# A change to a kernel

A Trainium2 kernel in raw Bass. Each change is traced through the code before it is run; then its result is given, and at the end why.

## The inputs

The reference program's inputs, by name, type and shape:

~~~text
x: float32 [16, 256, 128]
ctx_1024: float32 [16, 64, 128]
fside_BxSxS2_0: float32 [16, 256, 64]
mask_BxS2_ik0: int32 [16, 64]
mask_1x1xSxS2_ik0: int32 [1, 1, 256, 64]
mask_SxS2_bk1: bool [256, 64]
mask_BxS2_bf0: bool [16, 64]
g_xattn: float32 [4]
g_ffn: float32 [4]
L0_xattn_Wq_w: float32 [128, 128]
L0_xattn_Wq_b: float32 [128]
L0_xattn_Wk_w: float32 [128, 128]
L0_xattn_Wk_b: float32 [128]
L0_xattn_Wv_w: float32 [128, 128]
L0_xattn_Wv_b: float32 [128]
L0_xattn_Wo_w: float32 [128, 128]
L0_xattn_Wo_b: float32 [128]
L0_ffn_gate_w: float32 [8, 128]
L0_ffn_W1: float32 [8, 128, 512]
L0_ffn_b1: float32 [8, 512]
L0_ffn_W2: float32 [8, 512, 128]
L0_ffn_b2: float32 [8, 128]
L0_ffn_sW1: float32 [128, 512]
L0_ffn_sb1: float32 [512]
L0_ffn_sW2: float32 [512, 128]
L0_ffn_sb2: float32 [128]
L1_xattn_w_q: float32 [128, 128]
L1_xattn_b_q: float32 [128]
L1_xattn_w_k: float32 [128, 128]
L1_xattn_b_k: float32 [128]
L1_xattn_w_v: float32 [128, 128]
L1_xattn_b_v: float32 [128]
L1_xattn_w_o: float32 [128, 128]
L1_xattn_b_o: float32 [128]
L1_ffn_weight: float32 [128, 128]
L2_xattn_Wq: float32 [128, 128]
L2_xattn_bq: float32 [128]
L2_xattn_Wk: float32 [128, 128]
L2_xattn_bk: float32 [128]
L2_xattn_Wv: float32 [128, 128]
L2_xattn_bv: float32 [128]
L2_xattn_Wo: float32 [128, 128]
L2_xattn_bo: float32 [128]
L2_ffn_w_gate: float32 [128, 16]
L2_ffn_w_noise: float32 [128, 16]
L2_ffn_W1: float32 [16, 128, 256]
L2_ffn_b1: float32 [16, 256]
L2_ffn_W2: float32 [16, 256, 128]
L2_ffn_b2: float32 [16, 128]
L3_xattn_Wq: float32 [128, 128]
L3_xattn_bq: float32 [128]
L3_xattn_Wk: float32 [128, 128]
L3_xattn_bk: float32 [128]
L3_xattn_Wv: float32 [128, 128]
L3_xattn_bv: float32 [128]
L3_xattn_Wo: float32 [128, 128]
L3_xattn_bo: float32 [128]
L3_ffn_switch_w: float32 [128, 8]
L3_ffn_switch_b: float32 [8]
L3_ffn_w1: float32 [8, 128, 512]
L3_ffn_b1: float32 [8, 512]
L3_ffn_w2: float32 [8, 512, 128]
L3_ffn_b2: float32 [8, 128]
~~~

## The kernel

This version passes the check below. Parts that the changes do not touch are left out, as marked.

~~~python
from contextlib import ExitStack
import numpy as np
import concourse.bass as bass
from concourse import mybir
ALU = mybir.AluOpType
ACT = mybir.ActivationFunctionType
AXX = mybir.AxisListType.X
AXXY = mybir.AxisListType.XY
F32 = mybir.dt.float32
I32 = mybir.dt.int32
U32 = mybir.dt.uint32
U8 = mybir.dt.uint8
P = 128
B, S, SK, D = 16, 256, 64, 128
NH, DK = 16, 8
NT = B * S // P
CH = 4
NC = NT // CH
CT = CH * P
QT = S // P
GH = 4
NG = NH // GH
NP = NH // 2
LAYERS = 4
E0, F0 = 8, 512
CHOICES = (2, 1)
HT = NT // 2
# ... lines 28 to 32 left out
ZW = D + 4
# ... lines 34 to 40 left out
NV = 2 * DK + 2
VW = B * NP * NV
# ... lines 43 to 48 left out
        self.sem, self.base = sem, base
    def __call__(self, value):
        return self.sem, self.base + value
class Stage:
    def __init__(self, std=None, xn=None, xt=None, xnT=None, xs=None, kept=None, xa=None, ctx=None, kraw=None, vraw=None, kv=None, qp=None, qT=None, kblk=None, vblk=None, scores=None, mx=None, sub=None,
                 t=None, pT=None, o=None, attnT=None, y=None, x=None, esc=None, esum=None, erec=None, prob=None,
                 added=None, up=None, act=None, dup=None, dact=None, dy=None, copied=None, xgt=None, xgT=None, ye=None, ix=None):
        self.std, self.xn, self.xt, self.xnT, self.xs, self.kept, self.xa = std, xn, xt, xnT, xs, kept, xa
        self.ctx, self.kraw, self.vraw, self.kv, self.qp, self.qT, self.kblk, self.vblk = ctx, kraw, vraw, kv, qp, qT, kblk, vblk
        self.scores, self.mx, self.sub, self.t, self.pT, self.o = scores, mx, sub, t, pT, o
        self.esc, self.esum, self.erec, self.prob, self.added = esc, esum, erec, prob, added
        self.attnT, self.y, self.x = attnT, y, x
        self.up, self.act = up, act
        self.dup, self.dact, self.dy, self.copied, self.xgt, self.xgT, self.ye, self.ix = dup, dact, dy, copied, xgt, xgT, ye, ix
# ... lines 63 to 69 stand in the diff
    ctx = ExitStack()
    with ctx:
        def sb(name, shape, dt=F32):
            return ctx.enter_context(nc.sbuf_tensor(name, shape, dt))
        def pb(name, shape=(P, 512)):
            return ctx.enter_context(nc.psum_tensor(name, list(shape), F32))
        def sem(name):
            return ctx.enter_context(nc.semaphore(name))
        x = sb("x", [P, NT, D])
        xnT = sb("xnT", [P, NT * P])
        ctxz = sb("ctxz", [P, (2 * B + 1) * SK])
        ident = sb("ident", [P, P])
        hmask = sb("hmask", [P, GH, SK])
        wat = sb("wat", [P, LAYERS, 4, D])
        bqk = sb("bqk", [P, LAYERS, 2])
        bvh = sb("bvh", [P, D])
        bvc = sb("bvc", [P, LAYERS - 1])
        bx = sb("bx", [P, LAYERS - 1, D])
        bkm = sb("bkm", [P, LAYERS - 1, GH])
# ... lines 89 to 94 stand in the diff
        bias2 = sb("bias2", [P, QT, SK])
        bias3 = sb("bias3", [P, B, QT, SK])
        mk1 = bias3[:, 0:B // 2].rearrange("p b t k -> p (b t k)").bitcast(I32).rearrange("p (b k) -> p b k", b=B)
        mk2 = sb("mk2", [P, QT, SK], I32)
# ... lines 99 to 117 left out
        mean = sb("mean", [P, NT])
        vr = sb("vr", [P, 4, NT])
        xn = sb("xn", [P, 2, CH, D])
        xrows = sb("xrows", [P, NT, D])
        qTs = sb("qTs", [P, 2, S])
        kblk = sb("kblk", [P, 2, GH, SK])
        vblk = sb("vblk", [P, 2, NP, 4 * DK])
        ring = sb("ring", [P, NS, NH * SK])
        sbs, sp = ring[:, 0:2], ring[:, 2:6]
        pT = sb("pT", [P, 2, NP, P])
        mx = sb("mx", [P, 4, SK])
        kraw = sb("kraw", [P, 2, SK])
        vraw = sb("vraw", [P, 2, D])
        rden = sb("rden", [P, 2, SK])
        attnT = sb("attnT", [P, 2, P])
        hT = sp.rearrange("p j n -> p (j n)").rearrange("p (s f n) -> p s f n", s=2, f=F0 // P)
        wcopy = sp.rearrange("p j (w f n) -> p j w f n", w=2, f=F0 // P)
# ... lines 135 to 141 stand in the diff
        xgT = sbs[:, 1, :].rearrange("p (s n) -> p s n", s=2)
        hs = pT[:, 0].rearrange("p a q -> p (a q)").rearrange("p (s f n) -> p s f n", s=2, f=F0 // P)
        yb = pT[:, 1].rearrange("p a q -> p (a q)").rearrange("p (s n) -> p s n", s=2)
        pen1, pkp = (xrows[:, k * NT // 4:(k + 1) * NT // 4, :].rearrange("p t d -> p (t d)").rearrange("p (b k) -> p b k", b=B) for k in range(2))
# ... lines 146 to 157 left out
        rows = sb("rows", [P, NT * 2], I32)
# ... lines 159 to 161 left out
        iota8 = sb("iota8", [P, E0])
# ... lines 163 to 190 left out
        bvs = rden[:].rearrange("p s k -> p (s k)")
        psS = pb("psS", (P, NG, 512))
        psT = pb("psT")
        psM = pb("psM")
# ... lines 195 to 201 stand in the diff
        ln = stages("ln", LN_STEPS, len(LN_PLACE))
        LN = {n: Stage(**ln[k]) for n, k in LN_PLACE.items()}
        AT = [Stage(**stages("att", ATT_STEPS, 1)[0])]
        FF = [Stage(**stages(f"ffn{n}", dict.fromkeys(names.split(), 0), 1)[0])
              for n, names in enumerate((FFN_NAMES, "", "", FFN_NAMES))]
        s_stat = sem("stats")
        s_rn = sem("rstd_steps")
        s_setup = sem("setup")
        s_pen = sem("penalties")
        s_tg = sem("tanh_gates")
# ... lines 212 to 216 left out
        s_ont, s_onT, s_y, s_res = sem("heads_turned"), sem("heads_kept"), sem("projected"), sem("attention_added")
        s_qp, s_qT, s_s, s_kv = sem("queries"), sem("queries_kept"), sem("scores"), sem("keys_values_kept")
        s_first, s_part, s_bn1, s_bnq, s_bnf = sem("first_inverse_stds"), sem("half_chunks_combined"), sem("stats_after_experts"), sem("stats_for_queries"), sem("stats_for_ffn")
# ... lines 220 to 225 stand in the diff
        s_one = sem("value_ones_preset")
        s_four = sem("four_setup")
        s_rt = [sem("route0")]
# ... lines 229 to 233 left out
        s_sc, s_xl, s_st, s_ga = ([[sem(f"{name}{r}_{s}") for s in range(2)] for r in range(2)]
# ... lines 235 to 253 left out
        def moe_sync(sp_):
            q, n = FF[0], GROUPS[0] // 2
            def load(h, g, s, first):
                if not first:
                    sp_.wait_ge(*q.xgt(h * n + g - 1))
                sp_.dma_start(xg[:, s].rearrange("p (t d) -> p t d", t=CH), sorted_x[h][bass.ds(g * CT, CT), :].rearrange("(t p) d -> p t d", p=P)).then_inc(s_xl[0][s], 16)
            def store(h, g, s, size=CH):
                sp_.wait_ge(*q.ye(h * n + g + 1))
                sp_.dma_start(sorted_y[h][bass.ds(g * CT, size * P), :].rearrange("(t p) d -> p t d", p=P), yb[:, s, 0:size * P].rearrange("p (t d) -> p t d", t=size)).then_inc(s_st[0][s], 16)
            for h in range(2):
                sp_.wait_ge(s_sc[0][h], CHOICES[0] * HT * 16)
# ... lines 265 to 277 left out
        def last_moe_sync(sp_):
            q, n = FF[3], GROUPS[1] // 2
            def load(g):
                if g > 1:
                    sp_.wait_ge(*q.xgt(g - 1))
                sp_.dma_start(xg[:, g % 2].rearrange("p (t d) -> p t d", t=CH),
                              sorted_z[g // n][g % n * CT:(g % n + 1) * CT, 0:D].rearrange("(t p) d -> p t d", p=P)).then_inc(s_xl[1][g % 2], 16)
            def tokens_of(h):
                sp_.dma_start(ids[:, h, :], sorted_z[h][0:HALF[1] * P, D:D + 1].bitcast(I32).rearrange("(t p) o -> p (t o)", p=P), allow_slow_non_contiguous=True).then_inc(s_ids[h], 16)
            def outputs_of(h):
                for k in range(YS):
                    sp_.wait_ge(s_ys[k], scattered(k, (h + 1) * n))
                for cc in range(NC // 2):
                    sp_.dma_start(fetched[:, h * HT + cc * CH:h * HT + (cc + 1) * CH, :],
                                  token_y[h][cc * CT:(cc + 1) * CT, :].rearrange("(t p) d -> p t d", p=P)).then_inc(s_yl[cc], 16)
            for h in range(2):
                sp_.wait_ge(s_sc[1][h], HT * 16)
# ... lines 295 to 298 left out
                    load(h * n + g)
                    if h and g == 3:
                        outputs_of(0)
# ... lines 302 to 322 stand in the diff
            sp_.dma_start(tri[:], ins["tri"]).then_inc(ld["const"], 16)
            sp_.dma_start(first_row[:], ins["first_row"].partition_broadcast(P)).then_inc(ld["const"], 16)
            sp_.dma_start(tile_no[:], ins["tile_no"].partition_broadcast(1)).then_inc(ld["const"], 16)
            sp_.dma_start(b2[:], ins["b20"].partition_broadcast(P)).then_inc(ld["ffn0"], 16)
            for e in range(E0 + 1):
                sp_.dma_start(w1[:, e], ins["w10"][e]).then_inc(ld["ffn0"], 16)
                sp_.dma_start(w2[:, e], ins["w20"][e].rearrange("(c p) h -> p c h", p=P)).then_inc(ld["ffn0"], 16)
            sp_.dma_start(mk1, ins["mk1"].partition_broadcast(P)).then_inc(ld["mask"], 16)
            sp_.dma_start(mk2[:], ins["mk2"].rearrange("(t p) k -> p t k", p=P)).then_inc(ld["mask"], 16)
            sp_.dma_start(mk3[:], ins["mk3"].rearrange("(t p) k -> p t k", p=P)).then_inc(ld["mask"], 16)
            sp_.dma_start(kp3[:], ins["kp3"].partition_broadcast(P)).then_inc(ld["mask"], 16)
            sp_.dma_start(bias1[:], ins["bias1"].rearrange("b (t p) k -> p b t k", p=P)).then_inc(ld["mask"], 16)
            sp_.dma_start(token[:], ins["token"]).then_inc(ld["blank"], 16)
            for h in range(2):
                sp_.dma_start(sorted_z[h], ins["blank"]).then_inc(ld["blank"], 16)
            sp_.dma_start(wq4[:], ins["wq4"]).then_inc(ld["ffn1"], 16)
            for e in range(E2):
                sp_.dma_start(w21[:, e], ins["w12"][e]).then_inc(ld["ffn2"], 16)
                sp_.dma_start(w22[:, e], ins["w22"][e].rearrange("(c p) h -> p c h", p=P)).then_inc(ld["ffn2"], 16)
            sp_.dma_start(b21[:], ins["b21"]).then_inc(ld["ffn2"], 16)
            sp_.dma_start(b22[:], ins["b22"].partition_broadcast(P)).then_inc(ld["ffn2"], 16)
            sp_.wait_ge(s_setup, 2)
            with sp_.Fori(0, ROWS // CT) as g:
                for h in range(2):
                    sp_.dma_start(sorted_x[h][bass.ds(g * CT, CT), :].rearrange("(t p) d -> p t d", p=P), zeros.rearrange("p (t d) -> p t d", t=CH)).then_inc(ld["zero"], 16)
            if LAST > 1:
                moe_sync(sp_)
            if LAST > 7:
                sp_.wait_ge(s_pv, 2 * B * QT)
                for e in range(E0):
                    sp_.dma_start(w1[:, e], ins["w13"][e]).then_inc(ld["ffn3"], 16)
                    sp_.dma_start(w2[:, e], ins["w23"][e].rearrange("(c p) h -> p c h", p=P)).then_inc(ld["ffn3"], 16)
                sp_.dma_start(b2[:, 0:E0], ins["b23"].partition_broadcast(P)).then_inc(ld["ffn3"], 16)
                last_moe_sync(sp_)
            for c0, c1 in ((0, NC // 2), (NC // 2, NC // 2 + 2), (NC // 2 + 2, NC - 1), (NC - 1, NC)):
                sp_.wait_ge(*FF[3].x(c1))
                sp_.dma_start(out[c0 * CT:c1 * CT].rearrange("(t p) d -> p t d", p=P), x[:, c0 * CH:c1 * CH, :]).then_inc(s_out, 16)
            sp_.wait_ge(s_out, 4 * 16)
        def statistics(n, tile, count):
            for t in range(count):
                nc.vector.bn_stats(st[:, bass.ds(tile + t, 1), :], x[:, bass.ds(tile + t, 1), :]).then_inc(s_bn1 if n == 2 else s_stat, 1)
# ... lines 364 to 372 stand in the diff
            done = [RN_STEPS * LN_PLACE[n]]
            def step(op):
                done[0] += 1
                op.then_inc(s_rn, 1)
                dve.wait_ge(s_rn, done[0])
# ... lines 378 to 385 left out
            step(nc.vector.reciprocal(y, a))
            step(nc.vector.tensor_tensor(b_, y, y, ALU.mult))
            step(nc.vector.tensor_tensor(b_, b_, v, ALU.mult))
# ... lines 389 to 456 stand in the diff
        def spread_at(k):
            return (k - 6) // 4 if k % 4 == 2 and k > 5 else None
        def normed_at(k):
            return (k - 7) // 4 if k % 4 == 3 and k > 6 else None
        def turned_at(k):
            return (k - 8) // 4 if k % 4 == 0 and k > 7 else None
# ... lines 463 to 474 left out
        def turn_chunk(pe, c):
            pe.wait_ge(s_nr, c + 1)
            if c:
                pe.wait_ge(s_nk, c)
            for t in range(CH):
                mm = nc.tensor.transpose(psT[:, t * P:(t + 1) * P], xrows[:, c * CH + t, :], ident[:])
            mm.then_inc(s_nt, 1)
        def keep_chunk(act, c):
            act.wait_ge(s_nt, c + 1)
            nc.scalar.activation(xnT[:, c * CT:(c + 1) * CT], psT[:, :], ACT.Copy).then_inc(s_nk, 1)
        def router_logits(pe, c):
            pe.wait_ge(s_nk, c + 1)
            for t in range(c * CH, (c + 1) * CH):
                mm = nc.tensor.matmul(psM[:, t * E0:(t + 1) * E0], xnT[:, t * P:(t + 1) * P], gw[:, 0, :], start=True, stop=True)
            mm.then_inc(s_lg[0], 1)
        def known(k, low, high=NT + 2):
            return k is None or low <= k < high
        def att_tensor(pe, l):
            q = AT[l]
            def queries(b):
                nc.tensor.matmul(psM[:, 0:S], wat[:, l, 0, :], xnT[:, bass.ds(b * S, S)], start=True, stop=True).then_inc(q.qp.sem, 1)
            def keys_values(b, s):
                nc.tensor.matmul(psM[:, S:S + SK], wat[:, l, 1, :], ctxz[:, bass.ds(b * 2 * SK + SK, SK)], start=True, stop=True)
                for h in range(2):
                    at = S + SK + h * D // 2
                    mm = nc.tensor.matmul(psM[:, at:at + D // 2], ctxz[:, b * 2 * SK + (1 - h) * SK:b * 2 * SK + (3 - h) * SK],
                                          wat[:, l, 2, h * D // 2:(h + 1) * D // 2], start=True, stop=True)
                mm.then_inc(q.kv.sem, 1)
# ... lines 503 to 505 left out
            def scores(b, s, first):
                if not first:
                    pe.wait_ge(*q.sub(2 * b))
                if not isinstance(b, int) or b > 1:
                    keep_clock(psS[:, 0, 0:P], 4)
                pe.wait_ge(*q.qT(b + 1))
                pe.wait_ge(*q.kblk(b + 1))
                for g in range(NG):
                    r = slice(32 * g, 32 * g + 32)
                    for qt in range(QT):
                        mm = nc.tensor.matmul(psS[:, g, qt * 256:qt * 256 + 256], qTs[r, s, qt * P:(qt + 1) * P],
                                              kblk[r, s, :, :].rearrange("p h k -> p (h k)"), start=True, stop=True)
                mm.then_inc(q.scores.sem, 1)
            def transpose_rows(u, j, h, first):
                if not first:
# ... lines 521 to 527 stand in the diff
                for g in (2 * h, 2 * h + 1):
                    for pp in range(2):
                        a = 2 * g + pp
                        mm = nc.tensor.matmul(psO[32 * g:32 * g + 32, qt, 0:P], vblk[:, s, a, :], pT[:, qt, a, :],
# ... lines 532 to 534 left out
            def unit(u, b, s, qt, k):
                j = 2 * s + qt
                last_s = s if qt else 1 - s
                if turned_at(k - 1) is not None:
                    pe.wait_ge(s_nk, turned_at(k - 1) + 1)
                if known(k, 1, NT):
                    pe.wait_ge(*q.pT(2 * u))
                    keep_clock(psT[:, 0:P], 3)
                if known(k, 0, NT):
                    pe.wait_ge(*q.prob(u + 1))
                    transpose_rows(u, j, 0, k == 0)
                if qt == 0 and known(k, 0, NT - 2 * QT):
                    pe.wait_ge(*q.vraw(b + 2))
                    pe.wait_ge(*q.qT(b + 2))
                    keys_values(b + 2, s)
                    queries(b + 2)
                if known(k, 1, NT + 1):
                    if known(k, 3):
                        pe.wait_ge(*q.x(u - 2))
                    pe.wait_ge(*q.vblk(b + qt))
                    times_values(u - 1, last_s, 1 - qt, 0)
                if known(k, 0, NT):
                    transpose_rows(u, j, 1, False)
                if known(k, 1, NT + 1):
# ... lines 559 to 591 stand in the diff
            q = AT[l]
            def evac_queries(b, s):
                act.wait_ge(*q.qp(b + 1))
                nc.scalar.activation(qTs[:, s, :], psM[:, 0:S], ACT.Identity, bias=bqk[:, l, 0:1]).then_inc(q.qT.sem, 1)
            def evac_keys_values(b, s, first):
                act.wait_ge(*q.kv(b + 1))
                nc.scalar.activation(kraw[:, s, :], psM[:, S:S + SK], ACT.Identity, bias=bqk[:, l, 1:2]).then_inc(q.kraw.sem, 1)
                if not first:
                    act.wait_ge(*q.vblk(b - 1))
                nc.scalar.activation(vraw[:, s, :], psM[:, S + SK:S + SK + D], ACT.Copy).then_inc(q.vraw.sem, 1)
            def exp_rows(u, j):
                act.wait_ge(*q.sub(u + 1))
                nc.scalar.activation(sp[:, j, :], sp[:, j, :], ACT.Exp).then_inc(q.esc.sem, 1)
            def evac_rows(u, qt, h):
                act.wait_ge(*q.t(2 * u + h + 1))
                nc.scalar.activation(pT[:, qt, 4 * h:4 * h + 4, :].rearrange("p a q -> p (a q)"), psT[:, :], ACT.Copy).then_inc(q.pT.sem, 1)
            def unit(u, b, s, qt, k):
# ... lines 609 to 615 left out
                if turned_at(k) is not None:
                    keep_chunk(act, turned_at(k))
                if known(k, 0, NT - 3):
# ... lines 619 to 632 stand in the diff
            units(unit, 0)
            keep_chunk(act, NC - 2)
        def att_vector(dve, l):
            q = AT[l]
            def score_rows(u, b, j, first, early):
                qt = j % 2
                src = psS[:, :, qt * 256:(qt + 1) * 256]
                dve.wait_ge(*q.scores(b + 1))
                nc.vector.tensor_reduce(mx[:, j, :], src.rearrange("p g (h k) -> p k g h", h=GH), AXXY, ALU.max).then_inc(q.mx.sem, 1)
# ... lines 642 to 668 stand in the diff
                j = 2 * s + qt
                if known(k, 0, NT - 3):
                    score_rows(u + 3, b + 1 + qt, (j + 3) % 4, False, not known(k, 1))
# ... lines 672 to 678 stand in the diff
                    dve.wait_ge(*q.x(u - 1))
                    statistics(1, u - 2, 1)
            dve.wait_ge(s_tg, 1)
            for v in range(3):
                score_rows(v, v // QT, v, v < 2, True)
# ... lines 684 to 689 stand in the diff
                pool.wait_ge(*q.kraw(b + 1))
                if not early:
                    pool.wait_ge(*q.scores(b - 1))
                nc.gpsimd.tensor_tensor(kblk[:, s, :, :], kraw[:, s, :].rearrange("p (a k) -> p a k", a=1).broadcast_to([P, GH, SK]),
                                        hmask[:, :, :], ALU.mult).then_inc(q.kblk.sem, 1)
            def values(b, s, early):
                pool.wait_ge(*q.vraw(b + 1))
                if not early:
                    pool.wait_ge(*q.o(2 * b - 2))
                for pp in range(2):
                    op = nc.gpsimd.tensor_tensor(
                        vblk[:, s, :, :].rearrange("k (g e) c -> k g e c", e=2)[:, :, pp, 2 * DK * pp:2 * DK * (pp + 1)].rearrange("k g (h d) -> k g h d", h=2),
                        vraw[:, s, :].rearrange("k (h g e d) -> k g h e d", h=2, g=NG, e=2)[:, :, :, pp, :],
# ... lines 703 to 712 stand in the diff
                    keys(b + 2, s, False)
                if qt == 1 and known(k, 0, NT - QT):
                    values(b + 1, 1 - s, not known(k, 2))
                if known(k, 0, NT - 2):
                    scale(u + 2, (j + 2) % 4)
                if spread_at(k) is not None:
                    spread_chunk(pool, spread_at(k))
# ... lines 720 to 725 stand in the diff
        steps = [0]
        def step(op):
            steps[0] += 1
# ... lines 729 to 743 left out
        def route_vector(dve, added):
# ... lines 745 to 772 left out
            ps = psT[:, :].rearrange("p (w h t e) -> p w h t e", w=2, h=2, e=E0)
# ... lines 774 to 777 left out
            src = 0
            for d in (1, 2, 4, 8):
                step(nc.vector.tensor_tensor(upto[:, 1 - src, :, h:], upto[:, src, :, h:], upto[:, src, :, h - d:h + HT - d], ALU.add))
                src = 1 - src
# ... lines 782 to 837 left out
        def route_parts(dve, h):
# ... lines 839 to 846 left out
            hh, g, src = HT // 2, E0 // 2, 0
            ps = psB[:, 0:2 * HT * E0].rearrange("p (w t e) -> p w t e", w=2, e=E0)
# ... lines 849 to 859 left out
            def rank():
                src = 0
# ... lines 862 to 865 left out
                for d in (1, 2, 4, 8):
                    step(nc.vector.tensor_tensor(upto[:, 1 - src, hh:], upto[:, src, hh:], upto[:, src, hh - d:hh + HT - d], ALU.add))
                    src = 1 - src
# ... lines 869 to 955 left out
        def shared_sum(dve, c):
            q = FF[0]
            dve.wait_ge(*q.dy(c + 1))
            xt = x[:, c * CH:(c + 1) * CH, :].rearrange("p a d -> p (a d)")
# ... lines 960 to 1032 left out
        def combine(dve, r, h, cc):
# ... lines 1034 to 1036 left out
            for n in range(nch):
                if n:
                    dve.wait_ge(*q.ix(c + 1))
                for t in range(CH):
                    xt = x[:, bass.ds(c * CH + t, 1), :].rearrange("p a d -> p (a d)")
# ... lines 1042 to 1140 left out
        def fetch(pool, r, c, part):
# ... lines 1142 to 1147 left out
            at = c * nt % NT
# ... lines 1149 to 1155 left out
        def moe_gpsimd(pool, r):
# ... lines 1157 to 1161 left out
            for t in range(NT):
                for m in range(CHOICES[0]):
                    at = t * CHOICES[0] + m
# ... lines 1165 to 1206 left out
        def setup_tensor(pe):
            pe.wait_ge(s_tw, 1)
            for l in range(1, LAYERS):
                at = psM[:, l * D:(l + 1) * D]
# ... lines 1211 to 1213 left out
        def setup_vector(dve):
# ... lines 1215 to 1221 left out
            at = 2 * (LAYERS - 1) + 1
# ... lines 1223 to 1246 left out
        def fetch_at(n):
            many = {-1: 3, 0: 3, 1: 3, 2: 3, 3: 3, 4: 3, 5: 2, 6: 2, 7: 2}
            first = sum(many[k] for k in many if k < n)
# ... lines 1250 to 1314 left out
        def vals(l, b, p):
            at = (b * NP + p) * NV
# ... lines 1317 to 1326 left out
        def stream_tensor(pe):
# ... lines 1328 to 1356 left out
            def queries(n):
                pe.wait_ge(s_free, turn["query", n // 2] + 1)
                if n > AHEAD + 2:
                    pe.wait_ge(s_res, n - AHEAD - 2)
                nc.tensor.matmul(psY[:, 0:S], wat[:, layer(n), 0, :], xq[n // 2 % 2][:, n % 2 * S:n % 2 * S + S], start=True, stop=True).then_inc(s_qp, 1)
            def scores(n):
                pe.wait_ge(s_qT, n + 1)
                pe.wait_ge(s_free, turn["keys", layer(n), n % B // 8] + 1)
                if n:
                    pe.wait_ge(s_add, 2 * n)
                if up_at(n - AHEAD) is not None:
                    pe.wait_ge(s_relu, 4 * (up_at(n - AHEAD) + 1))
                kb = keysof(layer(n))
                for qt in range(QT):
                    for g in range(NG):
                        r = slice(32 * g, 32 * g + 32)
                        mm = nc.tensor.matmul(psS[:, g, qt * 256:qt * 256 + 256], qTs[r, n % 2, qt * P:(qt + 1) * P],
                                              kb[r, n % B].rearrange("p j k -> p (j k)"), start=True, stop=True)
                mm.then_inc(s_s, 1)
# ... lines 1376 to 1384 left out
            def weigh_values(u):
# ... lines 1386 to 1392 left out
                for half in range(2):
                    for r in range(4):
                        p = 4 * half + r
                        at = (QT * qt + half) * P
# ... lines 1397 to 1494 left out
        def stream_scalar(act):
            def keep_keys(l, h):
                act.wait_ge(s_full, turn["keys", l, h] + 1)
                for j in range(GH):
                    op = nc.scalar.activation(keysof(l)[:, h * 8:h * 8 + 8, j, :], psB.rearrange("p (b k) -> p b k", b=8), ACT.Identity,
                                              bias=bkm[:, l - 1, j:j + 1], scale=hmask[:, j, 0:1])
                op.then_inc(s_free, 1)
            def keep_values(l, g):
                act.wait_ge(s_full, turn["values", l, g] + 1)
                at = valsZ[l][:, 0:VW].rearrange("p (b a c) -> p b a c", b=B, c=NV)[:, g * 4:(g + 1) * 4]
# ... lines 1505 to 1531 left out
            def normalise(use):
                c, m, k = use[1] % NC, normed[use], place[use]
                if m > 1:
                    act.wait_ge(s_full, turn[[v for v in normed if normed[v] == m - 2][0]] + 1)
                to = normed_rows(use)
                if precomputed(*use):
                    act.wait_ge(s_first, 1)
                    scale, bias = lnr0[:, c], lnb0[:, c]
                else:
                    act.wait_ge(s_rstd, inverse[use] + 1)
                    scale, bias = lnr[:, k], lnb[:, k]
                for t in range(CH):
                    op = nc.scalar.activation(to[:, t, :], x[:, c * CH + t, :], ACT.Identity, bias=bias[:, t:t + 1], scale=scale[:, t:t + 1])
                op.then_inc(s_xn, 1)
# ... lines 1546 to 1591 left out
        def stream_vector(dve):
            def add_bias(u):
# ... lines 1594 to 1598 left out
                bias = bias2[:, qt, :] if l == 2 else (bias1 if l == 1 else bias3)[:, b, qt, :]
# ... lines 1600 to 1616 left out
            def add_attention(n):
# ... lines 1618 to 1620 left out
                xt = x[:, QT * b:QT * b + QT, :].rearrange("p a d -> p (a d)")
# ... lines 1622 to 1645 left out
            def add_ternary(c):
                use = turn["ternary", c]
                dve.wait_ge(s_full, use + 1)
                xt = x[:, CH * c:CH * c + CH, :].rearrange("p a d -> p (a d)")
# ... lines 1650 to 1652 left out
            def add_four(i):
# ... lines 1654 to 1656 left out
                xt = x[:, CH * c:CH * c + CH, :].rearrange("p a d -> p (a d)")
# ... lines 1658 to 1662 left out
            for keep in (valsA, valsB):
                nc.vector.memset(keep[:, VW:VW + 32 - NV], 0.0)
                nc.vector.tensor_copy(keep[:, 0:VW].rearrange("p (a c) -> p a c", c=NV)[:, :, 2 * DK:NV],
                                      sel[:, :].rearrange("p e -> p () e").broadcast_to([P, B * NP, 2])).then_inc(s_one, 1)
            dve.wait_ge(s_pen, 8)
            choose, rank, place_rows, gates = route_parts(dve, 0)
            for n in range(FIRST, NB + 4):
# ... lines 1670 to 1689 left out
                if n == RANK_AT - 2:
                    dve.wait_ge(ld["blank"], 3 * 16)
# ... lines 1692 to 1704 left out
        def stream_gpsimd(pool):
            def shift(u):
                pool.wait_ge(s_max, u + 1)
                rows_ = ring[:, u % NS, :].rearrange("p (h k) -> p h k", k=SK)
                nc.gpsimd.tensor_tensor(rows_, rows_, mx[:, u % 4, 0:NH].rearrange("p h -> p h ()").broadcast_to([P, NH, SK]), ALU.subtract).then_inc(s_shift, 1)
# ... lines 1710 to 1715 left out
            def add_row(use, row, done):
                c = use[1]
                pool.wait_ge(s_xn, normed[use] + 1)
                xt = x[:, c % NC * CH:c % NC * CH + CH, :]
                nc.gpsimd.tensor_tensor(xt, xt, row.rearrange("p d -> p () d").broadcast_to([P, CH, D]), ALU.add).then_inc(done, 1)
# ... lines 1721 to 1723 left out
            for n in range(FIRST, FINAL):
# ... lines 1725 to 1742 left out
                for c, m in fetch_at(n):
                    fetch(pool, 0, c, range(m, m + 1))
                if scatter_at(n) is not None:
# ... lines 1746 to 1754 stand in the diff
        @block.scalar
        def _(act):
            act.wait_ge(ld["gate"], 16)
# ... lines 1758 to 1763 stand in the diff
            gates_scalar(act, 1)
        @block.vector
        def _(dve):
            nc.vector.memset(ones1[:], 1.0)
# ... lines 1768 to 1774 left out
            nc.vector.memset(lnh0[:], -0.5)
            nc.vector.memset(sel[:], 0.0)
            nc.vector.memset(vblk[:], 0.0).then_inc(s_setup, 1)
# ... lines 1778 to 1787 stand in the diff
            tern_prepare_vector(dve)
            shared_sum(dve, 4)
            setup_vector(dve)
            for c in range(5, NC):
                shared_sum(dve, c)
            moe_vector(dve, 0)
            moe_vector(dve, 1, *stream_vector(dve))
# ... lines 1795 to 1802 stand in the diff
            stream_gpsimd(pool)
            last_experts_gpsimd(pool)
def kernel(**inputs):
# ... lines 1806 to 1808 left out
    T = lambda w: np.ascontiguousarray(np.swapaxes(w, -1, -2))
    att = [("L0_xattn_W{}_w", "L0_xattn_W{}_b"), ("L1_xattn_w_{}", "L1_xattn_b_{}"),
           ("L2_xattn_W{}", "L2_xattn_b{}"), ("L3_xattn_W{}", "L3_xattn_b{}")]
    col = lambda b: b.reshape(b.shape[:-1] + (-1, P))
    by_half = lambda w: np.ascontiguousarray(np.swapaxes(w.reshape(w.shape[:-1] + (NP, 2, DK)), -3, -2)).reshape(w.shape)
# ... lines 1814 to 1818 left out
    blank = np.zeros((ROWS3, ZW), np.float32)
    blank[:, D] = (HT * P + np.arange(ROWS3)).astype(np.int32).view(np.float32)
    data = {
        "x": a["x"].reshape(B * S, D),
        "ctxz": spaced,
# ... lines 1824 to 1831 stand in the diff
        "g": np.concatenate([a["g_xattn"], a["g_ffn"]]),
        "gw": np.ascontiguousarray(np.stack([T(a["L0_ffn_gate_w"]), a["L3_ffn_switch_w"]]).transpose(1, 0, 2)),
        "swb": a["L3_ffn_switch_b"],
        "b1": np.ascontiguousarray(np.stack([col(np.concatenate([a["L0_ffn_b1"], a["L0_ffn_sb1"][None]])),
# ... lines 1836 to 1859 left out
    ins = {k: nc.dram_tensor(k + "_dram", v.shape, mybir.dt.from_np(v.dtype), kind="ExternalInput").ap() for k, v in data.items()}
# ... lines 1861 to 1867 left out
~~~

## The check

Each version is built for the chip and then run in the instruction-level simulator with its race detector on. The run must end, and the outputs must be finite and agree with the reference within bounds. A version can fail by a data race, a semaphore race, a deadlock, NaN or inf, wrong values, a read of memory that it has not written, or a refusal by the build. The simulator fills memory that was never written with NaN and refuses most reads of bytes that still belong to an earlier tile. The race detector takes semaphore waits and drains, with what follows from them, as order. Queue order serves between TensorE's matmuls and transposes, except in the row-tile case below; on another engine it does not order a compute instruction's write after an earlier compute instruction's read, whatever the distance. It also counts as data races, when nothing orders them, two engines on one PSUM bank and 32-partition quadrant, reads included; two matmuls from different row tiles of one tiling mode into one bank and quadrant; and two Pool instructions in which different Q7 cores both read or both write the same 16 partitions, the cores being counted from each operand's start partition. A wait on an engine's compute instruction covers its earlier compute instructions. Most reads of SBUF or PSUM bytes last written under another tensor's name are refused, padding included.

## Change 1, to the kernel above

~~~diff
--- before.py
+++ after.py
@@ -63,7 +63,7 @@
 RN_STEPS = 13
 LN_STEPS = dict(std=1, xn=NC, xa=NC, xt=NC, xnT=NC)
 LN_PLACE = {0: 0}
-ATT_STEPS = dict(kraw=B, vraw=B, kv=B, qp=B, qT=B, kblk=B, vblk=B, scores=B, mx=NT, sub=NT, esc=NT, esum=4 * NT, erec=NT, prob=NT,
+ATT_STEPS = dict(kraw=B, vraw=B, kv=B, qp=B, qT=B, kblk=B, vblk=B, scores=B, mx=NT, sub=NT, esc=NT, esum=NT, erec=NT, prob=NT,
                  t=2 * NT, pT=2 * NT, o=NT, attnT=NT, y=NT, x=NT)
 FFN_NAMES = "up act y x dup dact dy copied xgt xgT ye ix"
 def build(nc, ins, out, sorted_x, sorted_y, sorted_z, token_y):
@@ -89,6 +89,7 @@
         sel = sb("sel", [P, 2])
         lnc = sb("lnc", [P, 2])
         bo = sb("bo", [1, LAYERS, D])
+        bo0 = sb("bo0", [P, D])
         ones1 = sb("ones1", [1, P])
         tg = sb("tg", [P, 2 * LAYERS])
         bias1 = sb("bias1", [P, B, QT, SK])
@@ -135,7 +136,6 @@
         b1copy = sb("b1copy", [P, CH, F0 // P])
         late = sb("late", [P, 5 * CT])
         zeros = late[:, 2 * CT:3 * CT]
-        hsum = late[:, 0:2 * CT]
         b2copy = late[:, 3 * CT:5 * CT].rearrange("p (s t d) -> p s t d", s=2, t=CH)
         wtn = b2copy[:, 0, 0:2]
         xg = sbs[:, 0, :].rearrange("p (s n) -> p s n", s=2)
@@ -195,7 +195,7 @@
         psO = pb("psO", (P, 2, 512))
         psV, psB, psY = psO[:, 0, :], psO[:, 1, :], psM[:]
         moe_out = [psO, psS[:, 2:4, :]]
-        ld = {n: sem("ld_" + n) for n in "x ctx const attw mask ffn0 ffn1 ffn2 ffn3 gate zero blank".split()}
+        ld = {n: sem("ld_" + n) for n in "x0 x1 first att0 ctx const attw mask ffn0 ffn1 ffn2 ffn3 gate zero blank".split()}
         def stages(prefix, steps, n):
             sems = {k: sem(f"{prefix}_{k}") for k in steps}
             return [{k: Count(sems[k], per_stage * before) for k, per_stage in steps.items()} for before in range(n)]
@@ -220,6 +220,7 @@
         s_lnp, s_xn = sem("norm_steps"), sem("normed")
         s_xq, s_xf = sem("normed_for_queries_kept"), sem("normed_for_ffn_kept")
         s_rstd = sem("inverse_stds")
+        s_b0 = sem("first_bias_added")
         s_bx, s_b2 = sem("attention_bias_added"), sem("expert_bias_added")
         s_full, s_free = sem("shared_bank_filled"), sem("shared_bank_read")
         s_up, s_relu = sem("four_up"), sem("four_relu")
@@ -302,21 +303,24 @@
             outputs_of(1)
         @block.sync
         def _(sp_):
-            sp_.dma_start(x[:], ins["x"].rearrange("(t p) d -> p t d", p=P)).then_inc(ld["x"], 16)
-            sp_.dma_start(ctxz[:], ins["ctxz"]).then_inc(ld["ctx"], 16)
-            sp_.dma_start(ident[:], ins["ident"]).then_inc(ld["const"], 16)
-            sp_.dma_start(hmask[:], ins["hmask"]).then_inc(ld["const"], 16)
-            sp_.dma_start(iota8[:], ins["iota8"].partition_broadcast(P)).then_inc(ld["const"], 16)
-            for l in range(LAYERS):
-                sp_.dma_start(wat[:, l], ins["wat"][l].rearrange("w i o -> i w o")).then_inc(ld["attw"], 16)
-            sp_.dma_start(bqk[:], ins["bqk"]).then_inc(ld["attw"], 16)
+            sp_.dma_start(ident[:], ins["ident"]).then_inc(ld["first"], 16)
+            for h in range(2):
+                sp_.dma_start(x[:, h * HT:(h + 1) * HT, :], ins["x"][h * HT * P:(h + 1) * HT * P].rearrange("(t p) d -> p t d", p=P)).then_inc(ld[f"x{h}"], 16)
+            sp_.dma_start(wat[:, 0], ins["wat"][0].rearrange("w i o -> i w o")).then_inc(ld["att0"], 16)
+            sp_.dma_start(hmask[:], ins["hmask"]).then_inc(ld["first"], 16)
+            sp_.dma_start(bqk[:], ins["bqk"]).then_inc(ld["att0"], 16)
             sp_.wait_ge(s_setup, 2)
             for h in range(2):
                 sp_.dma_start(bvh[64 * h:64 * h + 64, h * D // 2:(h + 1) * D // 2],
-                              ins["bv"][h].partition_broadcast(P // 2)).then_inc(ld["attw"], 16)
+                              ins["bv"][h].partition_broadcast(P // 2)).then_inc(ld["att0"], 16)
+            sp_.dma_start(bo0[:], ins["bo"][0].partition_broadcast(P)).then_inc(ld["att0"], 16)
+            sp_.dma_start(bo[:], ins["bo"].partition_broadcast(1)).then_inc(ld["att0"], 16)
+            sp_.dma_start(tg[:], ins["g"].partition_broadcast(P)).then_inc(ld["gate"], 16)
+            sp_.dma_start(ctxz[:], ins["ctxz"]).then_inc(ld["ctx"], 16)
+            for l in range(1, LAYERS):
+                sp_.dma_start(wat[:, l], ins["wat"][l].rearrange("w i o -> i w o")).then_inc(ld["attw"], 16)
             sp_.dma_start(bvc[:], ins["bvc"]).then_inc(ld["attw"], 16)
-            sp_.dma_start(bo[:], ins["bo"].partition_broadcast(1)).then_inc(ld["attw"], 16)
-            sp_.dma_start(tg[:], ins["g"].partition_broadcast(P)).then_inc(ld["gate"], 16)
+            sp_.dma_start(iota8[:], ins["iota8"].partition_broadcast(P)).then_inc(ld["const"], 16)
             sp_.dma_start(gw[:], ins["gw"]).then_inc(ld["const"], 16)
             sp_.dma_start(swb[:], ins["swb"].partition_broadcast(P)).then_inc(ld["const"], 16)
             sp_.dma_start(b1[:], ins["b1"]).then_inc(ld["const"], 16)
@@ -364,9 +368,9 @@
         def ln_vector(dve, n):
             q = LN[n]
             if n == 0:
-                dve.wait_ge(ld["x"], 16)
-                with dve.Fori(0, NC) as c:
-                    statistics(0, c * CH, CH)
+                for h in range(2):
+                    dve.wait_ge(ld[f"x{h}"], 16)
+                    statistics(0, h * HT, HT)
             dve.wait_ge(s_stat, (LN_PLACE[n] + 1) * NT)
             even, odd = st[:, :, 0:3], st[:, :, 3:6]
             v, y, a, b_ = (vr[:, k] for k in range(4))
@@ -389,68 +393,53 @@
             step(nc.vector.tensor_scalar(b_, b_, -0.5, 1.5, ALU.mult, ALU.add))
             step(nc.vector.tensor_tensor(y, y, b_, ALU.mult))
             step(nc.vector.scalar_tensor_tensor(a, mean[:], -1.0, y, ALU.mult, ALU.mult))
-            def chunk(c, s, first):
-                if not first:
-                    dve.wait_ge(*q.xt(c - 1))
-                for t in range(CH - 1):
-                    op = nc.vector.tensor_scalar(xn[:, s, t, :], x[:, bass.ds(c * CH + t, 1), :], mean[:, bass.ds(c * CH + t, 1)],
-                                                 y[:, bass.ds(c * CH + t, 1)], ALU.subtract, ALU.mult)
+            for c in range(NC):
+                for t in range(c * CH, c * CH + CH - 1):
+                    op = nc.vector.tensor_scalar(xrows[:, t, :], x[:, t, :], mean[:, t:t + 1], y[:, t:t + 1], ALU.subtract, ALU.mult)
                 op.then_inc(q.xn.sem, 1)
-            for s in range(2):
-                chunk(s, s, True)
-            with dve.Fori(1, NC // 2) as i:
-                for s in range(2):
-                    chunk(i * 2 + s, s, False)
-        def ln_scalar(act, n, after_first=None):
-            q = LN[n]
-            act.wait_ge(s_rn, RN_STEPS * LN_PLACE[n] + 5)
+        def first_norm_scalar(act, evac_queries):
+            q = LN[0]
+            def normalise(c):
+                t = c * CH + CH - 1
+                nc.scalar.activation(xrows[:, t, :], x[:, t, :], ACT.Identity, bias=vr[:, 2, t:t + 1], scale=vr[:, 1, t:t + 1]).then_inc(q.xa.sem, 1)
+            def evac(c):
+                act.wait_ge(*q.xt(c + 1))
+                nc.scalar.activation(xnT[:, c * CT:(c + 1) * CT], psO[:, c % 2, :], ACT.Copy).then_inc(q.xnT.sem, 1)
+            act.wait_ge(s_rn, 5)
             nc.scalar.activation(vr[:, 2], vr[:, 0], ACT.Sqrt).then_inc(q.std.sem, 1)
-            def normalise(c, s, first):
-                if not first:
-                    act.wait_ge(*q.xt(c - 1))
-                tile = c * CH + CH - 1
-                nc.scalar.activation(xn[:, s, CH - 1, :], x[:, bass.ds(tile, 1), :].rearrange("p a d -> p (a d)"), ACT.Identity,
-                                     bias=vr[:, 2, bass.ds(tile, 1)], scale=vr[:, 1, bass.ds(tile, 1)]).then_inc(q.xa.sem, 1)
-            def evac(c, s, first):
-                act.wait_ge(*q.xt(c + 1))
-                ps = psO[:, s, :]
-                nc.scalar.activation(xnT[:, bass.ds(c * CT, CT)], ps, ACT.Copy).then_inc(q.xnT.sem, 1)
-            act.wait_ge(s_rn, RN_STEPS * (LN_PLACE[n] + 1))
-            for s in range(2):
-                normalise(s, s, True)
-            for s in range(2):
-                evac(s, s, True)
-                normalise(2 + s, s, False)
-            if after_first is not None:
-                after_first()
-            with act.Fori(1, NC // 2 - 1) as i:
-                for s in range(2):
-                    evac(i * 2 + s, s, False)
-                    normalise(i * 2 + s + 2, s, False)
-            for s in range(2):
-                evac(NC - 2 + s, s, False)
-        def ln_tensor(pe, n, after_first=None, before_last=None):
-            q = LN[n]
-            def chunk(c, s, first):
+            act.wait_ge(s_rn, RN_STEPS)
+            normalise(0)
+            normalise(1)
+            evac(0)
+            normalise(2)
+            evac_queries(0, 0)
+            evac(1)
+            evac_queries(1, 1)
+            normalise(3)
+            for c in range(2, NC):
+                evac(c)
+                if c + 2 < NC:
+                    normalise(c + 2)
+        def first_norm_tensor(pe, queries, scores):
+            q = LN[0]
+            def chunk(c):
                 pe.wait_ge(*q.xn(c + 1))
                 pe.wait_ge(*q.xa(c + 1))
-                if not first:
+                if c > 1:
                     pe.wait_ge(*q.xnT(c - 1))
-                ps = psO[:, s, :]
                 for t in range(CH):
-                    mm = nc.tensor.transpose(ps[:, t * P:(t + 1) * P], xn[:, s, t, :], ident[:])
+                    mm = nc.tensor.transpose(psO[:, c % 2, t * P:(t + 1) * P], xrows[:, c * CH + t, :], ident[:])
                 mm.then_inc(q.xt.sem, 1)
-            for s in range(2):
-                chunk(s, s, True)
-            if after_first is not None:
-                after_first()
-            with pe.Fori(1, NC // 2 - 1) as i:
-                for s in range(2):
-                    chunk(i * 2 + s, s, False)
-            if before_last is not None:
-                before_last()
-            for s in range(2):
-                chunk(NC - 2 + s, s, False)
+            chunk(0)
+            pe.wait_ge(*q.xnT(1))
+            queries(0)
+            chunk(1)
+            pe.wait_ge(*AT[0].qT(1))
+            queries(1)
+            scores(0, 0, True)
+            for c in range(2, NC):
+                chunk(c)
+            pe.wait_ge(*q.xnT(NC))
         def units(unit, tail):
             for k in range(NT + tail):
                 unit(k, k // QT, k // QT % 2, k % QT, k)
@@ -521,7 +510,7 @@
                     pe.wait_ge(*q.pT(2 * u + h))
                 for i in range(4):
                     p = 4 * h + i
-                    mm = nc.tensor.transpose(psT[:, i * P:(i + 1) * P], sp[:, j, p * P:(p + 1) * P], ident[:])
+                    mm = nc.tensor.transpose(psT[:, i * P:(i + 1) * P], sp[:, j, :].rearrange("p (n a) -> p a n", a=NP)[:, p, :], ident[:])
                 mm.then_inc(q.t.sem, 1)
             def times_values(u, s, qt, h):
                 pe.wait_ge(*q.pT(2 * u + h + 1))
@@ -559,33 +548,19 @@
                     times_values(u - 1, last_s, 1 - qt, 1)
                 if known(k, 2):
                     pe.wait_ge(*q.attnT(u - 1))
-                    nc.tensor.matmul(psO[:, qt, 256:256 + D], attnT[:, qt, :], wat[:, l, 3, :], start=True, stop=False)
-                    nc.tensor.matmul(psO[:, qt, 256:256 + D], ones1[:, :], bo[:, l, :], start=False, stop=True).then_inc(q.y.sem, 1)
-                if turned_at(k) is not None:
-                    pe.wait_ge(*q.pT(min(2 * u + 2, 2 * NT)))
-                    turn_chunk(pe, turned_at(k))
-                if k == NT - 2 * QT:
-                    pe.wait_ge(*q.vraw(B))
-                    pe.wait_ge(*q.qT(B))
-                if k >= NT - 2 * QT:
-                    router_logits(pe, k - (NT - 2 * QT))
+                    nc.tensor.matmul(psO[:, qt, 256:256 + D], attnT[:, qt, :], wat[:, l, 3, :], start=True, stop=True).then_inc(q.y.sem, 1)
                 if qt == 0 and known(k, 0, NT - 2 * QT):
                     scores(b + 2, s, False)
-            def first_queries():
-                pe.wait_ge(*LN[2 * l].xnT(1))
-                pe.wait_ge(*q.vraw(2))
-                queries(0)
-                pe.wait_ge(*q.qT(1))
-                queries(1)
             pe.wait_ge(s_vz, 1)
-            if l == 0:
-                pe.wait_ge(ld["attw"], 9 * 16)
+            pe.wait_ge(ld["att0"], 6 * 16)
+            pe.wait_ge(ld["ctx"], 16)
             keys_values(0, 0)
             pe.wait_ge(*q.vraw(1))
             keys_values(1, 1)
-            ln_tensor(pe, 2 * l, first_queries, lambda: scores(0, 0, True))
-            pe.wait_ge(*LN[2 * l].xnT(NC))
+            pe.wait_ge(*q.vraw(2))
+            first_norm_tensor(pe, queries, scores)
             scores(1, 1, False)
+            pe.wait_ge(ld["const"], 7 * 16)
             for k in range(NT + 2):
                 unit(k, k // QT, k // QT % 2, k % QT, k)
         def att_scalar(act, l):
@@ -619,14 +594,10 @@
                     exp_rows(u + 3, (2 * s + qt + 3) % 4)
                 if normed_at(k) is not None:
                     normalise_chunk(act, normed_at(k))
-            if l == 0:
-                act.wait_ge(ld["attw"], 9 * 16)
-            def first_queries():
-                for b in range(2):
-                    evac_queries(b, b)
+            act.wait_ge(ld["att0"], 6 * 16)
             for b in range(2):
                 evac_keys_values(b, b, True)
-            ln_scalar(act, 2 * l, first_queries)
+            first_norm_scalar(act, evac_queries)
             exp_rows(0, 0)
             exp_rows(1, 1)
             exp_rows(2, 2)
@@ -642,27 +613,28 @@
                 dve.wait_ge(*q.mx(u + 1))
                 if not early:
                     dve.wait_ge(*q.t(2 * u - 6))
-                nc.vector.tensor_tensor(sp[:, j, :].rearrange("p (g h k) -> p g h k", g=NG, h=GH),
-                                        src.rearrange("p g (h k) -> p g h k", h=GH),
-                                        mx[:, j, :].rearrange("p (a c k) -> p a c k", a=1, c=1).broadcast_to([P, NG, GH, SK]),
-                                        ALU.subtract).then_inc(q.sub.sem, 1)
+                for e in range(2):
+                    op = nc.vector.tensor_tensor(sp[:, j, e * S * 2:(e + 1) * S * 2].rearrange("p (k g h) -> p k g h", g=NG // 2, h=GH),
+                                                 src[:, 2 * e:2 * e + 2].rearrange("p g (h k) -> p k g h", h=GH),
+                                                 mx[:, j, :].rearrange("p (k a c) -> p k a c", a=1, c=1).broadcast_to([P, SK, NG // 2, GH]),
+                                                 ALU.subtract)
+                op.then_inc(q.sub.sem, 1)
             def sum_rows(u, j, early):
                 dve.wait_ge(*q.esc(u + 1))
                 if not early:
                     dve.wait_ge(*q.prob(u - 1))
                 rd = rden[:, j % 2, :]
-                src, at, n = sp[:, j, :], 0, NH * SK // 2
-                for k in range(4):
-                    to = rd if n == SK else hsum[:, at:at + n]
-                    nc.vector.tensor_tensor(to, src[:, 0:n], src[:, n:2 * n], ALU.add).then_inc(q.esum.sem, 1)
-                    dve.wait_ge(*q.esum(4 * u + k + 1))
-                    src, at, n = to, at + n, n // 2
+                rows = sp[:, j, :].rearrange("p (e k a) -> p k e a", e=2, a=NP)
+                nc.vector.tensor_reduce(rd, rows, AXXY, ALU.add).then_inc(q.esum.sem, 1)
+                dve.wait_ge(*q.esum(u + 1))
                 nc.vector.reciprocal(rd, rd).then_inc(q.erec.sem, 1)
             def output(u, qt):
                 dve.wait_ge(*q.o(u + 1))
                 nc.vector.tensor_copy(attnT[:, qt, :], psO[:, qt, 0:P]).then_inc(q.attnT.sem, 1)
-            def residual(u, qt):
+            def residual(u, qt, k):
                 dve.wait_ge(*q.y(u + 1))
+                if k == 2:
+                    dve.wait_ge(s_b0, NC + 1)
                 xt = x[:, bass.ds(u, 1), :].rearrange("p a d -> p (a d)")
                 nc.vector.scalar_tensor_tensor(xt, psO[:, qt, 256:256 + D], tg[:, l:l + 1], xt, ALU.mult, ALU.add).then_inc(q.x.sem, 1)
             def unit(u, b, s, qt, k):
@@ -672,7 +644,7 @@
                 if known(k, 1, NT + 1):
                     output(u - 1, 1 - qt)
                 if known(k, 2):
-                    residual(u - 2, qt)
+                    residual(u - 2, qt, k)
                 if known(k, 0, NT - 2):
                     sum_rows(u + 2, (j + 2) % 4, not known(k, 0))
                 if known(k, 2):
@@ -684,6 +656,15 @@
                 if v:
                     sum_rows(v - 1, v - 1, True)
             units(unit, 2)
+        def first_bias(pool):
+            pool.wait_ge(s_tg, 1)
+            nc.gpsimd.tensor_tensor(bo0[:], bo0[:], tg[:, 0:1].broadcast_to([P, D]), ALU.mult).then_inc(s_b0, 1)
+            pool.wait_ge(s_b0, 1)
+            for c in range(NC):
+                pool.wait_ge(*LN[0].xn(c + 1))
+                pool.wait_ge(*LN[0].xa(c + 1))
+                xc = x[:, c * CH:(c + 1) * CH, :]
+                nc.gpsimd.tensor_tensor(xc, xc, bo0[:].rearrange("p (t d) -> p t d", t=1).broadcast_to([P, CH, D]), ALU.add).then_inc(s_b0, 1)
         def att_gpsimd(pool, l):
             q = AT[l]
             def keys(b, s, early):
@@ -703,10 +684,10 @@
                         bvh[:, :].rearrange("k (h g e d) -> k g h e d", h=2, g=NG, e=2)[:, :, :, pp, :], ALU.add)
                 op.then_inc(q.vblk.sem, 1)
             def scale(u, j):
-                buf = sp[:, j, :].rearrange("p (h k) -> p h k", k=SK)
-                rd = rden[:, j % 2, :].rearrange("p (a k) -> p a k", a=1)
+                buf = sp[:, j, :].rearrange("p (e k a) -> p e k a", e=2, a=NP)
+                rd = rden[:, j % 2, :].rearrange("p (e k a) -> p e k a", e=1, a=1)
                 pool.wait_ge(*q.erec(u + 1))
-                nc.gpsimd.tensor_tensor(buf, buf, rd.broadcast_to([P, NH, SK]), ALU.mult).then_inc(q.prob.sem, 1)
+                nc.gpsimd.tensor_tensor(buf, buf, rd.broadcast_to([P, 2, SK, NP]), ALU.mult).then_inc(q.prob.sem, 1)
             def unit(u, b, s, qt, k):
                 j = 2 * s + qt
                 if qt == 0 and known(k, 0, NT - 2 * QT):
@@ -720,6 +701,7 @@
             for b in range(2):
                 keys(b, b, True)
             values(0, 0, True)
+            first_bias(pool)
             for v in range(1, 3):
                 scale(v - 1, v - 1)
             units(unit, 0)
@@ -1746,9 +1728,11 @@
                     scatter_rows(pool, 0, scatter_at(n))
         @block.tensor
         def _(pe):
-            pe.wait_ge(ld["const"], 9 * 16)
+            pe.wait_ge(ld["first"], 2 * 16)
             pe.wait_ge(s_setup, 1)
             att_tensor(pe, 0)
+            pe.wait_ge(ld["const"], 7 * 16)
+            pe.wait_ge(ld["attw"], 4 * 16)
             shared_tensor(pe)
             moe_tensor(pe, 0)
             moe_tensor(pe, 1, *stream_tensor(pe))
@@ -1758,6 +1742,7 @@
             nc.scalar.activation(tg[:], tg[:], ACT.Tanh).then_inc(s_tg, 1)
             act.wait_ge(s_setup, 1)
             att_scalar(act, 0)
+            act.wait_ge(ld["const"], 7 * 16)
             shared_scalar(act)
             moe_scalar(act, 0)
             moe_scalar(act, 1, stream_scalar(act))
@@ -1778,10 +1763,11 @@
             dve.wait_ge(s_setup, 2)
             nc.vector.memset(sel[0:64, 0:1], 1.0)
             nc.vector.memset(sel[64:128, 1:2], 1.0).then_inc(s_vz, 1)
-            dve.wait_ge(s_tg, 1)
-            dve.wait_ge(ld["const"], 9 * 16)
             ln_vector(dve, 0)
             att_vector(dve, 0)
+            dve.wait_ge(ld["first"], 2 * 16)
+            dve.wait_ge(ld["const"], 7 * 16)
+            dve.wait_ge(ld["att0"], 6 * 16)
             ternary_sum(dve)
             route_vector(dve, lambda c: shared_sum(dve, c))
             shared_sum(dve, 3)
@@ -1795,8 +1781,8 @@
         @block.gpsimd
         def _(pool):
             pool.wait_ge(ld["ctx"], 16)
-            pool.wait_ge(ld["const"], 9 * 16)
-            pool.wait_ge(ld["attw"], 9 * 16)
+            pool.wait_ge(ld["first"], 2 * 16)
+            pool.wait_ge(ld["att0"], 6 * 16)
             pool.wait_ge(s_vz, 1)
             att_gpsimd(pool, 0)
             moe_gpsimd(pool, 0)
@@ -1824,8 +1810,8 @@
         "ident": np.eye(P, dtype=np.float32),
         "hmask": np.repeat((head[:, None] == np.arange(GH)).astype(np.float32)[:, :, None] / np.float32(np.sqrt(DK)), SK, 2).astype(np.float32),
         "iota8": (np.arange(E0) - E0).astype(np.float32),
-        "wat": np.stack([np.stack([by_half(T(a[w.format(n)])) if n == "v" else T(a[w.format(n)]) for n in "qkvo"]) for w, _ in att]),
-        "bqk": np.ascontiguousarray(np.stack([np.stack([a[b.format(n)] for n in "qk"]) for _, b in att]).transpose(2, 0, 1)),
+        "wat": np.stack([np.stack([by_half(T(a[w.format(n)])) if n == "v" or n in "qk" and l == 0 else T(a[w.format(n)]) for n in "qkvo"]) for l, (w, _) in enumerate(att)]),
+        "bqk": np.ascontiguousarray(np.stack([np.stack([a[b.format(n)] if l else by_half(a[b.format(n)]) for n in "qk"]) for l, (_, b) in enumerate(att)]).transpose(2, 0, 1)),
         "bv": by_half(a[att[0][1].format("v")]).reshape(2, D // 2),
         "bvc": np.ascontiguousarray(np.stack([a[b.format("v")] for _, b in att[1:]]).T),
         "bo": np.stack([a[b.format("o")] for _, b in att]),
~~~

### Trace

1. Hunks in order.
 - `ATT_STEPS`: `esum` goes from 4*NT to NT.
 - New SBUF tensor `bo0` [P, D]; the view `hsum` of `late` goes.
 - `ld` gains `x0 x1 first att0` and loses `x`; `s_b0` is new.
 - Sync: loads are reordered and regrouped.
 - `ln_vector`: statistics per half; normalised rows go to `xrows`, not `xn`.
 - `first_norm_scalar` and `first_norm_tensor` replace `ln_scalar` and `ln_tensor` (banks of psO, `xnT`).
 - `transpose_rows`: strided view of `sp`.
 - `att_tensor.unit`: one output matmul without the `bo` matmul; the blocks that call `turn_chunk` and `router_logits` are deleted.
 - Prologues of `att_tensor` and `att_scalar`; new layout of `sp` in `score_rows`, `sum_rows` and `scale`.
 - `residual` waits on `s_b0`; `first_bias` is added on Pool.
 - Waits per engine block; host permutation of q and k weights.

2. Load counts. `first`: ident, hmask, 2. `att0`: wat[0], bqk, two bvh, bo0, bo, 6. `attw`: three wat and bvc, 4. `const`: iota8, gw, swb, b1, tri, first_row, tile_no, 7. The waits are 2*16, 6*16, 4*16 and 7*16, so each is met only by the full total. The bvh loads still follow `sp_.wait_ge(s_setup, 2)`.

3. Statistics. `statistics(0, h * HT, HT)` runs for h=0 and 1 with HT=16, giving 32 increments of `s_stat`; the wait is `(0+1)*NT` = 32. Tiles 0..15 wait for `x0`, 16..31 for `x1`. The counts agree.

4. Does the first-norm pipeline cycle? ACT: normalise(0), (1), evac(0), normalise(2), evac_queries(0), evac(1), evac_queries(1), normalise(3), then evac(c), normalise(c+2). PE: chunk(0) needs xa 1; `pe.wait_ge(*q.xnT(1))` needs evac(0), which needs xt 1; queries(0); chunk(1) needs xa 2; qT(1) comes from evac_queries(0); queries(1); scores(0) needs kblk(1), made by Pool from kraw(1), which ACT emitted earlier. Middle trip c=4: xa(5) follows evac(2), which needs xt(3) from chunk(2), and xnT(3) is that same evac. Last trip c=7: xa(8) follows evac(5). No cycle. Bank c%2 of psO is rewritten only after `q.xnT(c - 1)`, so ACT's read of that bank is over.

5. Is `xrows` safe as a staging buffer? DVE writes tiles 0..2 of each chunk, ACT tile 3; PE waits xn and xa. Later `normalise_chunk` on ACT rewrites `xrows`, after every evac has waited for `xt`, which covers PE's reads and, through PE's waits, DVE's writes. Closed by `act.wait_ge(*q.xt(c + 1))`.

6. `first_bias`: bo0 is loaded under `att0`, for which Pool waits; `s_tg` covers `tg`; `pool.wait_ge(s_b0, 1)` orders the scaled bo0. The add into x of chunk c waits xn(c+1) and xa(c+1); a wait on an engine's compute instruction covers its earlier compute instructions, so the bn_stats reads are covered too. There are 1+8 = 9 increments, and `dve.wait_ge(s_b0, NC + 1)` at k=2 waits for 9 before the first residual. Pool cannot block this, since xa(8) needs only PE and ACT steps from step 4. All operands are SBUF, so GpSimd may touch them.

7. Softmax layout. `sub` writes e*512 + k*8 + (g*4+h); the two ops cover e=0 and 1, and only the second increments, covering the first. `sum_rows` reduces e and a, leaving k; `scale` broadcasts over e and a. `transpose_rows` takes a stride of 8 over 128 columns, (e,k) for pair a=p. Host `by_half` permutes q and k to match. esum: one increment per unit, wait u+1. The layout holds.

8. The deleted blocks in `att_tensor.unit`. Removed are:
 `if turned_at(k) is not None:` … `turn_chunk(pe, turned_at(k))`, `if k == NT - 2 * QT:` with its waits on `q.vraw(B)` and `q.qT(B)`, and `if k >= NT - 2 * QT:` `router_logits(...)`.
 The hunk header says 33 old and 19 new lines; counting the printed lines gives the same, so the deletion is real and nothing is added in its place. `turn_chunk` holds `mm.then_inc(s_nt, 1)`. Who still waits on `s_nt`? `keep_chunk`: `act.wait_ge(s_nt, c + 1)`, and ACT's unit still has `if turned_at(k) is not None: keep_chunk(act, turned_at(k))`.

9. By hand. `turned_at(8)` = 0. At k=8 ACT waits s_nt >= 1. On PE, unit 8 formerly issued `turn_chunk(pe, 0)`; now it issues none. At k=9 PE still runs `if turned_at(k - 1) is not None: pe.wait_ge(s_nk, turned_at(k - 1) + 1)`, that is s_nk >= 1, and `s_nk` is incremented only by `keep_chunk`. So ACT waits for a turn that PE never issues, while PE waits for ACT's keep.

10. Could another call supply the increment? The old loop, k up to NT+1 = 33, turned chunks 0..6 (k=8..32), so chunk 7 must be turned after the loop, presumably in `shared_tensor`, whose lines are left out. That call stands after `att_tensor(pe, 0)` in PE's program, behind the wait PE is stuck on at k=9. No other engine can issue a PE transpose. The left-out lines 503-505 and 532-534 lie in a function before `scores` and in `times_values`, and were not changed, so a turn there would have given a second increment per chunk in the version that passes. The cycle stands.

11. Remaining. The loss of the `router_logits` calls would leave psM logits for chunks 0..5 unwritten, met only later. `pe.wait_ge(ld["const"], 7 * 16)` before the loop is satisfiable. DVE's dropped early wait on `s_tg` is restored by `dve.wait_ge(s_tg, 1)` ahead of `score_rows`.

12. Forecast. Steps 2 to 7 show no earlier race or refusal up to unit 8. The missing producer of `s_nt` is certain on every schedule: ACT stops in unit 8, PE in unit 9, and DVE, Pool and sync then starve. The run should hang.

Verdict before the run: it deadlocks (chance of passing: 3 in 100).

### Result

The version deadlocked.

~~~text
DeadlockException: Deadlock detected!
simulate(): machine quiescent with 10 timeline(s) still parked — deadlock:
  Core 0: PE waits for ACT, ACT waits for PE.
  The program has branches, so an instruction said to be still to come may never run.
  Core 0: PE is stuck at I-755 (EventSemaphore, just before kernel.py:494): ffn0_kept (Sem235) is 0 and must be >= 1. ACT I-7849 (Activation, kernel.py:473) would add 1, but ACT is stuck at it; 7 more instructions would add to it.
  Core 0: ACT is stuck at I-7849 (Activation, kernel.py:473): ffn0_turned (Sem234) is 0 and must be >= 1. PE I-1661 (Matmult, kernel.py:469) would add 1, but comes 705 instructions after I-755, where PE is stuck.
  Core 0: PL is stuck at I-17436 (TensorTensor, kernel.py:690): att_erec (Sem132) is 11 and must be >= 12. DVE I-10799 (Reciprocal, kernel.py:630) would add 1, but comes 4 instructions after I-10792, where DVE is stuck; 20 more instructions would add to it.
  Core 0: DVE is stuck at I-10792 (TensorCopy, kernel.py:633): att_o (Sem136) is 8 and must be >= 9. PE I-781 (Matmult, kernel.py:520) would add 1, but comes 21 instructions after I-755, where PE is stuck; 23 more instructions would add to it
~~~

## Trying a fix

Steps 8 to 10 found it. PE parks on `ffn0_kept` 0, needing 1, from `turned_at(k - 1)`; ACT on `ffn0_turned` 0 in `keep_chunk`. The PE Matmult 705 instructions later is likely the remaining turn after attention. Pool and DVE starve. The deleted turns must return, together with step 11's `router_logits` calls.

~~~diff
--- before.py
+++ after.py
@@ -550,4 +550,12 @@
                     pe.wait_ge(*q.attnT(u - 1))
                     nc.tensor.matmul(psO[:, qt, 256:256 + D], attnT[:, qt, :], wat[:, l, 3, :], start=True, stop=True).then_inc(q.y.sem, 1)
+                if turned_at(k) is not None:
+                    pe.wait_ge(*q.pT(min(2 * u + 2, 2 * NT)))
+                    turn_chunk(pe, turned_at(k))
+                if k == NT - 2 * QT:
+                    pe.wait_ge(*q.vraw(B))
+                    pe.wait_ge(*q.qT(B))
+                if k >= NT - 2 * QT:
+                    router_logits(pe, k - (NT - 2 * QT))
                 if qt == 0 and known(k, 0, NT - 2 * QT):
                     scores(b + 2, s, False)
~~~

PE turns chunk 0 in unit 8 after the copies of `psT` have ended, so ACT can keep it and PE passes unit 9. Chunks 0 to 6 are turned in units 8 to 32, and logits of chunks 0 to 5 return in units 28 to 33, after the last reads of queries and values in `psM`. The load wait before the loop covers `gw`. A later fault hidden by the early stop, in `xrows` or left-out lines, is the remaining risk; it looks small. Chance of passing: 91 in 100.

The patched version passed the check.

The run confirms that the restored block breaks the cycle and that nothing hidden behind it fails the check; the patched version was not run on a chip. It cures the fault, adds no order beyond the original block's, and gives up no other part of the change. The `router_logits` half was not tested alone, so its need is argued from the code. That the later Matmult turns the last chunk remains a guess at left-out lines. No other printed place needs mending.

## Why change 1 failed

Each wait needs an increment that can still be reached before the waiting chain blocks; the rule comes from the code and the message. Before the change, PE issued the turn in the trip before its own wait for the kept chunk, which protected both engines. A chip would hang too: the Trainium skill's page "Debugging Trainium Hangs" lists unsatisfiable semaphore waits as a cause. A chip was not run.

The trace in hindsight. Steps 8 and 9 decided it, and they hold. One reason in step 6 is false, though its conclusion holds: `xa(8)` does not need only PE and ACT steps, since each `chunk` on PE also waits for DVE's `xn`, and `scores(0, 0, True)`, ahead of chunk(2), waits for Pool's `kblk(1)`; Pool issues that in `keys(0, 0, True)`, before `first_bias`, so no cycle follows.

Step 10 guessed that chunk 7 is turned after the loop; the message's later Matmult fits that but does not prove it. Step 5 relied on the unprinted body of `normalise_chunk`; the patched version ran past those trips with no race reported. The second fault, named in step 11, the lost `router_logits` calls for chunks 0 to 5, was never reached in the failing run; the patched version does not have it, since the same block restores them.

To carry over. When a change drops a block from one engine's unrolled loop, list every increment made inside the functions it calls, and check each remaining wait on those semaphores on every engine for a producer that is issued before the waiting chain blocks.
